# A change to a kernel

A Trainium2 kernel in raw Bass. Each change is traced through the code before it is run; then its result is given, and at the end why.

## The inputs

From the reference program:

~~~python
kernel_name = 'mk_xattn_seq_d4_seqx_r8_eb9bf3'
~~~

The reference program's inputs, by name, type and shape:

~~~text
x: float32 [8, 100, 256]
ctx_1024: float32 [8, 1444, 128]
pos_1xS: int32 [1, 100]
mask_BxS2_bk0: bool [8, 1444]
mask_BxS_ik0: int32 [8, 100]
L0_xattn_ln_q_g: float32 [256]
L0_xattn_ln_q_b: float32 [256]
L0_xattn_Wq: float32 [256, 1024]
L0_xattn_Wkv: float32 [128, 2048]
L0_xattn_Wo: float32 [1024, 256]
L0_xattn_attn_gate: float32 [1]
L0_xattn_ln_ff_g: float32 [256]
L0_xattn_ln_ff_b: float32 [256]
L0_xattn_W1: float32 [256, 1024]
L0_xattn_W2: float32 [1024, 256]
L0_xattn_ff_gate: float32 [1]
L1_xattn_ln_in_w: float32 [256]
L1_xattn_ln_post_attn_w: float32 [256]
L1_xattn_ln_post_cross_w: float32 [256]
L1_xattn_v_qkv: float32 [256, 768]
L1_xattn_l_qkv: float32 [256, 768]
L1_xattn_v_dense: float32 [256, 256]
L1_xattn_l_dense: float32 [256, 256]
L1_xattn_cq_w: float32 [256, 128]
L1_xattn_ckv_w: float32 [128, 256]
L1_xattn_cdense_w: float32 [128, 256]
L1_xattn_v_gate: float32 [256, 688]
L1_xattn_v_up: float32 [256, 688]
L1_xattn_v_down: float32 [688, 256]
L1_xattn_l_gate: float32 [256, 688]
L1_xattn_l_up: float32 [256, 688]
L1_xattn_l_down: float32 [688, 256]
L2_xattn_W_mem: float32 [256, 128]
L2_xattn_W_gate: float32 [256, 512]
L2_xattn_b_gate: float32 [256]
L2_xattn_norm_w: float32 [256]
L3_xattn_W_mem: float32 [256, 128]
L3_xattn_W_gate: float32 [256, 512]
L3_xattn_b_gate: float32 [256]
L3_xattn_norm_w: float32 [256]
~~~

## The kernel

This version passes the check below. Parts that the changes do not touch are left out, as marked.

~~~python
import numpy as np
import concourse.bass as bass
from concourse import mybir
from contextlib import ExitStack
FP32 = mybir.dt.float32
FP32R = mybir.dt.float32r
U8 = mybir.dt.uint8
I32 = mybir.dt.int32
ALU = mybir.AluOpType
ACT = mybir.ActivationFunctionType
AX = mybir.AxisListType
P = 128
B, S, D = 8, 100, 256
T = B * S
HALF = T // 2
C = D // P
SK, DM = 1444, 128
HEADS = 16
DH0 = 64
F0 = 1024
HD1, CHD1 = 16, 8
FF1 = 688
FC1 = -(-FF1 // P)
BIG = 3.0e38
FMAX = 3.4e38
CHUNKS = 12
FULL = 10
TAIL = (SK - FULL * P) // 2
assert FULL * P + 2 * TAIL == SK
def chunk_rows(c):
    return P if c < FULL else TAIL
def chunk_start(c):
    return c * P if c < FULL else FULL * P + (c - FULL) * TAIL
PIECES = [(0, 512), (512, 1024), (1024, SK)]
WIDE = dict(groups=[[128] * 4, [128] * 3, [128] * 3, [128, 128, 64]],
            q_pieces=[(0, 3), (3, 6), (6, 8), (8, 11), (11, 14), (14, 16)],
            tiles=[[c] for c in range(CHUNKS)], ring=3, item_slots=10, rb_slot=8)
NARROW = dict(groups=[[S]], q_pieces=[(0, 1)],
              tiles=[[0, 1, 2, 3], [4, 5, 6, 7], [8, 9], [10, 11]], ring=2, item_slots=3, rb_slot=3)
ATTS = [dict(WIDE, kind=0, c_pieces=2), dict(WIDE, kind=1, c_pieces=1),
        dict(NARROW, kind=2, c_pieces=1), dict(NARROW, kind=3, c_pieces=1)]
def head_at(n):
    return 2 * n if n < HEADS // 2 else 2 * n - HEADS + 1
LEAD = 1024
def batch_counts(a):
    nu = sum(len(g) for g in a["groups"])
    ng, nt, nq = len(a["groups"]), len(a["tiles"]), len(a["q_pieces"])
    return dict(raw_t=16, raw_n=32, raw_m=16 if a["kind"] == 0 else 0, q_in=16,
                t_hi=1, n_hi=1, t_lo=1, n_lo=1, bias=1 if a["kind"] == 0 else 0,
                qbd=1 if a["kind"] == 1 else 0, q_mm=nq, q_hi=nq, q_lo=nq,
                s_mm=3 * nu, s_neg=3 * nu, nmax=nu, p_exp=nu, rden=nu, diag=nu,
                t_mm=ng * nt, pt_hi=ng * nt, pt_lo=ng * nt, pv_mm=ng * nt,
                rb_mm=ng, rb_sb=ng, o_ev=ng, c_mm=a["c_pieces"], c_ev=a["c_pieces"])
COUNTS = [batch_counts(a) for a in ATTS]
STARTED_BY = dict(sync=["raw_t", "raw_n", "raw_m", "q_in"],
# ... lines 56 to 59 left out
def build_layers(nc, ins, out):
    ctx = ExitStack()
    with ctx:
        def sb(name, shape, dt=FP32):
            return ctx.enter_context(nc.sbuf_tensor(name, shape, dt))
        def sem(name):
            return ctx.enter_context(nc.semaphore(name))
# ... lines 67 to 95 left out
        ps = ctx.enter_context(nc.psum_tensor("ps", [P, 8, 512], FP32))
# ... lines 97 to 100 left out
        outT = work[:, 1536:3136]
# ... lines 102 to 126 left out
        wv0 = watt[:, 1024:2048]
        wck = watt[:, 2048:2176]
        wcv = watt[:, 2176:2304]
        wcvh = watt[:, 0:2048].rearrange("p (h n) -> p h n", h=HEADS)
        wmem = watt[:, 0:256].rearrange("p (c n) -> p c n", c=C)
        wmemT = watt[:, 256:512]
        wgate = watt[:, 512:1536].rearrange("p (c n) -> p c n", c=4)
        big8 = big[:, :].rearrange("p (c t) -> p c t", c=8)
# ... lines 135 to 140 left out
        cT = big[:, T:2 * T]
        qbd1 = big[:, 4 * T:6 * T]
        hexp = big[:, 0:12 * HALF].rearrange("p (e c t) -> p e c t", e=2, c=FC1)
        mc = big[:, 0:2 * T].rearrange("p (c t) -> p c t", c=C)
# ... lines 145 to 154 left out
        VEC = {n: k for k, n in enumerate(
            ["ln_q_g", "ln_q_b", "ln_ff_g", "ln_ff_b", "ln_in", "ln_cross", "ln_post", "n2", "n3", "b2", "b3"])}
        def vcol(name, c):
            return vec[:, 2 * VEC[name] + c:2 * VEC[name] + c + 1]
        A = {n: sem(n) for names in STARTED_BY.values() for n in names}
# ... lines 160 to 182 left out
        DENSE = ["q0", "o0", "f1", "f2", "qk", "rt", "vt", "d1", "cq", "cd", "gu", "dn", "g2", "g3"]
# ... lines 184 to 216 left out
        def at(l, name, i, j, k=0):
            n = COUNTS[l][name]
            return i * (2 * n) + (base[l][name] + j * n + k)
        def done(l, name):
            return base[l + 1][name]
        def wait(eng, l, name, i, j, k=0):
            eng.wait_ge(A[name], at(l, name, i, j, k))
        def carry_wait(eng, name):
            eng.sem_inc(passed[name], 1)
        def next_batch(i, j):
            return i, j + 1
        def plan(a, k, nxt):
            groups = a["groups"]
            last = k == len(groups) - 1
            if last and not nxt:
                return []
            ng = 0 if last else k + 1
            items = [("q", x) for x in range(len(a["q_pieces"]))] if last else []
            items += [("s", ng, u, j) for u in range(len(groups[ng])) for j in range(3)]
            n = len(items)
            return [(m * a["item_slots"] // n, it) for m, it in enumerate(items)]
        def unit_index(a, g, u):
            return sum(len(x) for x in a["groups"][:g]) + u
        def unit_col(a, g, u):
            return sum(sum(x) for x in a["groups"][:g]) + sum(a["groups"][g][:u])
        def slot_of(a, g, u, j):
            odd = (g if len(a["groups"]) > 1 else j) % 2
            return 4 * odd + u
        def q_cols(a, x):
            h0, h1 = a["q_pieces"][x]
            return h0 * S, h1 * S
        def q_need(a, col):
            return next(x + 1 for x in range(len(a["q_pieces"])) if q_cols(a, x)[1] >= min(col, q_cols(a, len(a["q_pieces"]) - 1)[1]))
        def s_cols(a):
            return P if a["kind"] < 2 else S
        block = ctx.enter_context(nc.Block())
        @block.sync
        def _(sp):
# ... lines 255 to 257 left out
            for dst, src in [(vec[:, :], ins["vec"]), (ident[:, :], ins["ident"]),
# ... lines 259 to 261 left out
                             (tt_i, ins["tt"].partition_broadcast(P))]:
                sp.dma_start(dst, src).then_inc(load_consts, 16)
            sp.dma_start(wq, ins["wq"]).then_inc(load_w0, 16)
            sp.dma_start(wk0, ins["wk0"]).then_inc(load_w0, 16)
            sp.dma_start(wv0, ins["wv0"]).then_inc(load_w0, 16)
            def attention_loads(l):
                a = ATTS[l]
                with sp.Fori(0, B // 2) as i:
                    for j in range(2):
# ... lines 271 to 280 left out
                        if l == 0:
                            sp.dma_start(qb[:, j, :].rearrange("p (c t) -> p c t", c=8),
                                         big8[:, :, bass.ds(b * S, S)]).then_inc(A["q_in"], 16)
                        elif l == 1:
                            sp.dma_start(qb[:, j, 0:S], cq[:, bass.ds(b * S, S)]).then_inc(A["q_in"], 16)
                        else:
                            sp.dma_start(qb[:, j, 0:2 * S].rearrange("p (c t) -> p c t", c=C),
                                         x[:, :, bass.ds(b * S, S)]).then_inc(A["q_in"], 16)
                        if l == 0:
                            wait(sp, l, "bias", i, j - 1, 1)
# ... lines 291 to 312 left out
            sp.dma_start(causal, ins["causal"]).then_inc(load_rot, 16)
            sp.wait_ge(A["c_mm"], done(0, "c_mm"))
            sp.dma_start(wck, ins["wck"]).then_inc(load_w1att, 16)
            sp.dma_start(wcv, ins["wcv"]).then_inc(load_w1att, 16)
# ... lines 317 to 321 left out
            with sp.Fori(0, B // 2) as i:
                for j in range(2):
                    b = sp.snap(i * 2 + j)
                    sp.wait_ge(sa_ctt, i * 2 + (LEAD + j - 1))
                    carry_wait(sp, "loads")
                    sp.dma_start(qkb[:, j, :, :], qk[:, :, bass.ds(b * S, S)]).then_inc(sa_in[j], 16)
                    sp.dma_start(vb[:, j, :], vtok[:, bass.ds(b, 1), :].rearrange("p o d -> p (o d)"))\
                      .then_inc(sa_in[j], 16)
# ... lines 330 to 358 left out
        def _(pe):
# ... lines 360 to 362 left out
            def bank(t, m):
                return ps[:, 4 * t + m % 4, 0:HALF]
            def half(ap, t):
                return ap[:, t * HALF:(t + 1) * HALF]
# ... lines 367 to 382 left out
            def dense(name, tiles, operands, ready):
                for t in range(2):
                    ready(t)
                    for m in range(tiles):
                        if m >= 4:
                            pe.wait_ge(ev[name], t * tiles + m - 3)
                        ops = operands(t, m)
                        rows = ops[0][0].shape[1]
                        for n, (w, v) in enumerate(ops):
                            last = pe.matmul(bank(t, m)[0:rows, :], w, v, start=n == 0, stop=n == len(ops) - 1)
                        last.then_inc(mm[name], 1)
            def attention(l):
                a = ATTS[l]
                groups, tiles, ring = a["groups"], a["tiles"], a["ring"]
                nu = sum(len(g) for g in groups)
                nq, nt, ngr = len(a["q_pieces"]), len(tiles), len(groups)
                def q_piece(i, j, xq):
                    p = j % 2
                    c0, c1 = q_cols(a, xq)
                    if xq < 3:
                        wait(pe, l, "s_neg", i, j - 1, 3 * nu - 3 + xq + 1)
                    else:
                        wait(pe, l, "q_lo", i, j, xq - 2)
                    if l == 1:
                        wait(pe, l, "qbd", i, j, 1)
                    elif xq == 0:
                        wait(pe, l, "q_in", i, j, 16)
                    dst = ps[:, xq % 3, :]
                    if l == 0:
                        h0, h1 = a["q_pieces"][xq]
                        for n in range(h0, h1):
                            h = head_at(n)
                            r = DH0 * (h % 2)
                            last = pe.matmul(dst[:, (n - h0) * S:(n - h0 + 1) * S], wk0[r:r + DH0, h // 2, :],
                                             qb[r:r + DH0, p, (h // 2) * S:(h // 2 + 1) * S], start=True, stop=True)
                    elif l == 1:
                        last = pe.matmul(dst[:, 0:c1 - c0], wck, qbd1[:, c0:c1], start=True, stop=True)
                    else:
                        for c in range(C):
                            last = pe.matmul(dst[:, 0:S], wmem[:, c, :], qb[:, p, c * S:(c + 1) * S],
                                             start=c == 0, stop=c == C - 1)
                    last.then_inc(A["q_mm"], 1)
                def s_piece(i, j, g, u, jj):
                    p = j % 2
                    n = 3 * unit_index(a, g, u) + jj
                    col = unit_col(a, g, u)
                    m = s_cols(a)
                    if jj == 0:
                        wait(pe, l, "q_lo", i, j, q_need(a, col + m))
                    if n == 0:
                        wait(pe, l, "t_lo", i, j, 1)
                    if n < 3:
                        if nq == 1 and n > 0:
                            wait(pe, l, "s_neg", i, j - 1, 3 * nu - 3 + n + 1)
                        else:
                            wait(pe, l, "q_lo", i, j, nq if nq == 1 else nq - 3 + n + 1)
                    else:
                        wait(pe, l, "s_neg", i, j, n - 2)
                    k0, k1 = PIECES[jj]
                    dst = ps[0:m, jj, 0:k1 - k0]
                    for r, (w, v) in enumerate([(qhi, thi), (qhi, tlo), (qlo, thi)]):
                        last = pe.matmul(dst, w[:, p, col:col + m], v[:, p, k0:k1], start=r == 0, stop=r == 2)
                    last.then_inc(A["s_mm"], 1)
                def t_tile(i, j, k, c):
                    tt = k * nt + c
                    if c == 0:
                        wait(pe, l, "p_exp", i, j, unit_index(a, k, len(groups[k]) - 1) + 1)
                    wait(pe, l, "pt_lo", i, j, tt - ring + 1)
                    dst = ps[:, 3 + tt % ring, :]
                    off = 0
                    for ch in tiles[c]:
                        kr, ks = chunk_rows(ch), chunk_start(ch)
                        for u, rows in enumerate(groups[k]):
                            src = wide[0:rows, slot_of(a, k, u, j), ks:ks + kr]
                            last = pe.transpose(dst[0:kr, off:off + rows], src, ident[0:rows, 0:rows])
                            off += rows
                    last.then_inc(A["t_mm"], 1)
                def pv_tile(i, j, k, c):
                    p = j % 2
                    tt = k * nt + c
                    if c == 0:
                        wait(pe, l, "n_lo", i, j, 1)
                        wait(pe, l, "o_ev", i, j, k)
                    wait(pe, l, "pt_lo", i, j, tt + 1)
                    w = sum(groups[k])
                    for n, ch in enumerate(tiles[c]):
                        kr = chunk_rows(ch)
                        for r, (lh, rh) in enumerate([(nhi, pthi), (nhi, ptlo), (nlo, pthi)]):
                            last = pe.matmul(ps[:, 6, 0:w], lh[0:kr, p, ch, :],
                                             rh[0:kr, tt % ring, n * w:(n + 1) * w],
                                             start=ch == 0 and r == 0, stop=ch == CHUNKS - 1 and r == 2)
                    last.then_inc(A["pv_mm"], 1)
                def rb(i, j, k):
                    wait(pe, l, "diag", i, j, unit_index(a, k, len(groups[k]) - 1) + 1)
                    if k == 0:
                        wait(pe, l, "c_ev", i, j, 0)
                    else:
                        wait(pe, l, "rb_sb", i, j, k)
                    off = 0
                    for u, rows in enumerate(groups[k]):
                        last = pe.matmul(ps[:, 7, off:off + rows], ones[0:rows, :], diag[0:rows, u, 0:rows],
                                         start=True, stop=True)
                        off += rows
                    last.then_inc(A["rb_mm"], 1)
                def c_stage(i, j):
                    wait(pe, l, "o_ev", i, j, ngr)
                    for xc_ in range(a["c_pieces"]):
                        if xc_ == 0:
                            wait(pe, l, "rb_sb", i, j, ngr)
                        else:
                            wait(pe, l, "c_ev", i, j, xc_)
                        if l == 0:
                            for h in range(8 * xc_, 8 * xc_ + 8):
                                r, c = DH0 * (h % 2), (h // 2 - 4 * xc_) * S
                                n = next(n for n in range(HEADS) if head_at(n) == h)
                                last = pe.matmul(ps[r:r + DH0, 7, c:c + S], wv0[:, h * DH0:(h + 1) * DH0],
                                                 outT[:, n * S:(n + 1) * S], start=True, stop=True)
                        elif l == 1:
                            for h in range(HEADS):
                                last = pe.matmul(ps[:, 7, 0:S], wcvh[:, h, :], outT[:, h * S:(h + 1) * S],
                                                 start=h == 0, stop=h == HEADS - 1)
                        else:
                            for c in range(C):
                                last = pe.matmul(ps[:, 7, c * S:(c + 1) * S], wmemT[:, c * P:(c + 1) * P],
                                                 outT[:, 0:S], start=True, stop=True)
                        last.then_inc(A["c_mm"], 1)
                def item(i, j, it):
                    if it[0] == "q":
                        q_piece(i, j, it[1])
                    else:
                        s_piece(i, j, *it[1:])
                def step(i, j, k, nxt):
                    last = k == ngr - 1
                    items = plan(a, k, nxt)
                    for s in range(nt + 2):
                        if s < nt:
                            t_tile(i, j, k, s)
                        for at_slot, it in items:
                            if at_slot == s:
                                item(*(next_batch(i, j) if last else (i, j)), it)
                        if s >= 2:
                            pv_tile(i, j, k, s - 2)
                        if s == a["rb_slot"]:
                            rb(i, j, k)
                    if last:
                        c_stage(i, j)
                for xq in range(nq):
                    q_piece(0, 0, xq)
                for u in range(len(groups[0])):
                    for jj in range(3):
                        s_piece(0, 0, 0, u, jj)
                with pe.Fori(0, B // 2 - 1) as i:
                    for j in range(2):
                        for k in range(ngr):
                            step(i, j, k, True)
                for j in range(2):
                    for k in range(ngr):
                        step(B // 2 - 1, j, k, j == 0)
            pe.wait_ge(pos_ok, 5)
            for n in range(2):
                last = pe.matmul(ps[:, 7, n * S:(n + 1) * S], postab[:, n * P:(n + 1) * P], onehot, start=True, stop=True)
            last.then_inc(cossin_mm, 1)
            norm(0, True)
            def ready(t):
                pe.wait_ge(norm_ok, 2 * t + 2)
                if t == 0:
                    pe.wait_ge(load_w0, 48)
                    pe.wait_ge(cossin_ok, 1)
# ... lines 551 to 553 left out
            def ready(t):
                pe.wait_ge(A["c_ev"], done(0, "c_ev"))
                pe.wait_ge(load_wo, 16)
            dense("o0", 2, lambda t, m: [(wo[:, c, m * P:(m + 1) * P], half(big8[:, c, :], t)) for c in range(8)], ready)
            norm(1, True)
            def ready(t):
                pe.wait_ge(norm_ok, 4 + 2 * t + 2)
                pe.wait_ge(load_w12, 32)
            dense("f1", 8, lambda t, m: [(w1[:, c, m * P:(m + 1) * P], half(xn[:, c, :], t)) for c in range(C)], ready)
            def ready(t):
                pe.wait_ge(ev["f1"], 8 * t + 8)
            dense("f2", 2, lambda t, m: [(w2[:, c, m * P:(m + 1) * P], half(big8[:, c, :], t)) for c in range(8)], ready)
            norm(2, False)
            def experts(w, t, m, n=P):
                return [(w[:, e, c, m * P:m * P + n], half(xe[:, e, c, :], t)) for e in range(2) for c in range(C)]
            def ready(t):
                pe.wait_ge(xe_l, t + 1)
                pe.wait_ge(load_qkv, 48)
# ... lines 572 to 580 left out
            def ready(t):
                pe.wait_ge(ev["vt"], 4 * t + 4)
                pe.wait_ge(load_rot, 32)
            dense("rt", 4, lambda t, m: [(rot, half(qk[:, m, :], t))], ready)
            def sa_scores(i, j):
                p = j % 2
                pe.wait_ge(sa_kbd, i * 2 + (LEAD + j + 1))
                for n in range(4):
                    pe.wait_ge(sa_m, i * 8 + (LEAD + 4 * (j - 1) + n + 1))
                    last = pe.matmul(ps[0:S, n, 0:4 * S], qkb[:, p, n // 2, :], kbd[:, p, 4 * n:4 * n + 4, :],
                                     start=True, stop=True)
                    last.then_inc(sa_s, 1)
# ... lines 593 to 620 left out
            def ready(t):
                pe.wait_ge(xe_l, 2 + t + 1)
                pe.wait_ge(load_d1, 32)
            dense("d1", 2, lambda t, m: experts(wdn1, t, m), ready)
            norm(3, False)
            def ready(t):
                pe.wait_ge(norm_ok, 12 + 2 * t + 2)
# ... lines 628 to 632 left out
            def ready(t):
                pe.wait_ge(A["c_ev"], done(1, "c_ev"))
                pe.wait_ge(load_cd, 16)
            dense("cd", 2, lambda t, m: [(wcd[:, m * P:(m + 1) * P], half(cT, t))], ready)
# ... lines 637 to 662 left out
            for l in (2, 3):
# ... lines 664 to 670 left out
                def ready(t):
                    pe.wait_ge(A["c_ev"], done(l, "c_ev"))
                dense(name, 2, lambda t, m: [(wgate[:, n, m * P:(m + 1) * P], half((x if n < 2 else mc)[:, n % 2, :], t))
                                             for n in range(4)], ready)
                norm(l + 3, False)
        @block.scalar
        def _(act):
# ... lines 678 to 682 left out
            def bank(t, m):
                return ps[:, 4 * t + m % 4, 0:HALF]
            def tok(ap, t):
                return ap[:, :, t * HALF:(t + 1) * HALF]
# ... lines 687 to 700 left out
            def x_ready(n, t):
                if n == 2:
                    act.wait_ge(ev["f2"], 2 * t + 2)
                elif n == 3:
                    act.wait_ge(ev["d1"], 2 * t + 2)
                elif n == 4:
                    act.wait_ge(ev["cd"], 2 * t + 2)
                else:
                    act.wait_ge(fuse, 4 * (n - 5) + 2 * t + 2)
            def attention(l):
                a = ATTS[l]
                groups, tiles, ring = a["groups"], a["tiles"], a["ring"]
                nt, ngr = len(tiles), len(groups)
                scale = 1.0 if l < 2 else D ** -0.5
                def q_hi(i, j, xq):
                    wait(act, l, "q_mm", i, j, xq + 1)
                    c0, c1 = q_cols(a, xq)
                    act.activation(qhi[:, j % 2, c0:c1], ps[:, xq % 3, 0:c1 - c0], ACT.Copy, scale=scale)\
                       .then_inc(A["q_hi"], 1)
                def p_exp(i, j, g, u):
                    s = slot_of(a, g, u, j)
                    m = s_cols(a)
                    wait(act, l, "nmax", i, j, unit_index(a, g, u) + 1)
                    act.activation(wide[0:m, s, :], wide[0:m, s, :], ACT.Exp, bias=negmax[0:m, s:s + 1], scale=-1.0,
                                   accum_out=den[0:m, s:s + 1]).then_inc(A["p_exp"], 1)
                def pt_hi(i, j, k, c):
                    tt = k * nt + c
                    kr = chunk_rows(tiles[c][0])
                    w = sum(groups[k]) * len(tiles[c])
                    wait(act, l, "pv_mm", i, j, tt - ring + 1)
                    wait(act, l, "t_mm", i, j, tt + 1)
                    act.activation(pthi[0:kr, tt % ring, 0:w], ps[0:kr, 3 + tt % ring, 0:w], ACT.Copy)\
                       .then_inc(A["pt_hi"], 1)
                def rb_out(i, j, k):
                    g_par = (k if ngr > 1 else j) % 2
                    w = sum(groups[k])
                    wait(act, l, "o_ev", i, j, k - 1)
                    wait(act, l, "rb_mm", i, j, k + 1)
                    act.activation(rbc[:, g_par, 0:w], ps[:, 7, 0:w], ACT.Copy).then_inc(A["rb_sb"], 1)
                def c_out(i, j):
                    b = i * 2 + j
                    for xq in range(a["c_pieces"]):
                        wait(act, l, "c_mm", i, j, xq + 1)
                        if l == 0:
                            dst, w = big8[:, 4 * xq:4 * xq + 4, bass.ds(b * S, S)], 4
                        elif l == 1:
                            dst, w = cT[:, bass.ds(b * S, S)].unsqueeze(1), 1
                        else:
                            dst, w = mc[:, :, bass.ds(b * S, S)], 2
                        act.activation(dst, ps[:, 7, 0:w * S].rearrange("p (c t) -> p c t", c=w), ACT.Copy)\
                           .then_inc(A["c_ev"], 1)
                def step(i, j, k, nxt):
                    last = k == ngr - 1
                    items = plan(a, k, nxt)
                    bi = next_batch(i, j) if last else (i, j)
                    for s in range(nt + 2):
                        if s < nt:
                            pt_hi(i, j, k, s)
                        for at_slot, it in items:
                            if at_slot == s and it[0] == "q":
                                q_hi(*bi, it[1])
                        for at_slot, it in items:
                            if at_slot == s - 1 and it[0] == "s" and it[3] == 2:
                                p_exp(*bi, it[1], it[2])
                        if s == a["rb_slot"] + 1:
                            rb_out(i, j, k)
                    if last:
                        c_out(i, j)
                for xq in range(len(a["q_pieces"])):
                    q_hi(0, 0, xq)
                for u in range(len(groups[0])):
                    p_exp(0, 0, 0, u)
                with act.Fori(0, B // 2 - 1) as i:
                    for j in range(2):
                        for k in range(ngr):
                            step(i, j, k, True)
                for j in range(2):
                    for k in range(ngr):
                        step(B // 2 - 1, j, k, j == 0)
            act.wait_ge(load_consts, 16 * 8)
            act.activation(tgate[:, :], tgate[:, :], ACT.Tanh).then_inc(gates_ok, 1)
            act.wait_ge(consts, 1)
            norm(0, True, eps5)
            act.wait_ge(consts, 2)
            for t in range(2):
                for m in range(8):
                    act.wait_ge(mm["q0"], 8 * t + m + 1)
                    act.activation(big8[:, m, t * HALF:(t + 1) * HALF], bank(t, m), ACT.Copy, scale=DH0 ** -0.5)\
                       .then_inc(ev["q0"], 1)
            attention(0)
            norm(1, True, eps5)
            for t in range(2):
                for m in range(8):
                    act.wait_ge(mm["f1"], 8 * t + m + 1)
                    act.activation(big8[:, m, t * HALF:(t + 1) * HALF], bank(t, m), ACT.Gelu).then_inc(ev["f1"], 1)
            norm(2, False, eps6)
            for t in range(2):
                for m in range(4):
                    act.wait_ge(mm["qk"], 4 * t + m + 1)
                    act.activation(qk[:, m, t * HALF:(t + 1) * HALF], bank(t, m), ACT.Copy).then_inc(ev["qk"], 1)
            for b in range(B):
                act.wait_ge(mm["vt"], b + 1)
                act.activation(vtok[:, b, :], ps[0:S, b, 0:D], ACT.Copy).then_inc(ev["vt"], 1)
            def sa_exp(i, j):
                act.wait_ge(sa_sub, i * 2 + (LEAD + j + 1))
                act.activation(sself[:, :, :], sself[:, :, :], ACT.Exp).then_inc(sa_e, 1)
            def sa_rest(i, j):
                for n in range(4):
                    act.wait_ge(sa_t, i * 8 + (4 * j + n + 1))
                    act.activation(ptself[:, 4 * n:4 * n + 4, :], ps[0:S, 4 + n % 2, 0:4 * S]
                                   .rearrange("p (h q) -> p h q", h=4), ACT.Copy).then_inc(sa_pt, 1)
                act.wait_ge(sa_ctt, i * 2 + (LEAD + j + 1))
                act.activation(ctxT[:, :, bass.ds((i * 2 + j) * S, S)],
                               ps[:, 7, 0:2 * S].rearrange("p (c t) -> p c t", c=C), ACT.Copy).then_inc(sa_out, 1)
            with act.Fori(0, B // 2) as i:
                for j in range(2):
# ... lines 817 to 843 left out
        def _(dve):
# ... lines 845 to 849 left out
            def chain(ins):
                steps[0] += 1
                ins.then_inc(norm_step, 1)
                dve.wait_ge(norm_step, steps[0])
            def bank(t, m):
                return ps[:, 4 * t + m % 4, 0:HALF]
            def tok(ap, t):
                return ap[:, :, t * HALF:(t + 1) * HALF]
            def both(ap):
                return ap.unsqueeze(1).to_broadcast([P, C, HALF])
            def norm(n, centre, g, bvec, dst=xn):
                if centre:
                    for t in range(2):
# ... lines 863 to 877 left out
            def residual(name, gcol=None):
                for t in range(2):
                    for m in range(C):
                        dve.wait_ge(mm[name], 2 * t + m + 1)
                        xs = x[:, m, t * HALF:(t + 1) * HALF]
                        if gcol is None:
                            dve.tensor_tensor(xs, bank(t, m), xs, ALU.add).then_inc(ev[name], 1)
                        else:
                            dve.scalar_tensor_tensor(xs, bank(t, m), tgate[:, gcol:gcol + 1], xs, ALU.mult, ALU.add)\
                               .then_inc(ev[name], 1)
            def expert_tokens(n, src, src_ready):
                for t in range(2):
                    src_ready(t)
                    dve.tensor_tensor(tok(xe[:, 0, :, :], t), tok(src, t), both(vm[:, t * HALF:(t + 1) * HALF]), ALU.mult)\
                       .then_inc(xe_v, 1)
            def attention(l):
                a = ATTS[l]
                groups, tiles, ring = a["groups"], a["tiles"], a["ring"]
# ... lines 896 to 898 left out
                def t_hi(i, j):
                    wait(dve, l, "s_mm", i, j - 1, 0)
                    wait(dve, l, "raw_t", i, j, 16)
                    dve.tensor_copy(thi[:, j % 2, :], raw[:, 0:SK]).then_inc(A["t_hi"], 1)
                def n_hi(i, j):
                    wait(dve, l, "pv_mm", i, j - 1, 0)
                    wait(dve, l, "raw_n", i, j, 32)
                    dve.tensor_copy(nhi[:, j % 2, :, :], raw.rearrange("p (c d) -> p c d", c=CHUNKS)).then_inc(A["n_hi"], 1)
                def make_bias(i, j):
                    if l == 0:
                        wait(dve, l, "raw_m", i, j, 16)
                        dve.tensor_scalar(bias[:, j % 2, :], mask_u8, BIG, -BIG, ALU.mult, ALU.add)\
                           .then_inc(A["bias"], 1)
                def q_lo(i, j, xq):
                    c0, c1 = q_cols(a, xq)
                    wait(dve, l, "q_hi", i, j, xq + 1)
                    dve.scalar_tensor_tensor(qlo[:, j % 2, c0:c1], ps[:, xq % 3, 0:c1 - c0], scale,
                                             qhi[:, j % 2, c0:c1].bitcast(FP32), ALU.mult, ALU.subtract)\
                       .then_inc(A["q_lo"], 1)
                def s_neg(i, j, g, u, jj):
                    n = 3 * unit_index(a, g, u) + jj
                    s = slot_of(a, g, u, j)
                    m = s_cols(a)
                    k0, k1 = PIECES[jj]
                    if n == 0 and l > 0 and isinstance(i, int) and i == 0:
                        dve.wait_ge(bias_zero, l)
                    if jj == 0 and u == 0:
                        if n == 0 and l == 0:
                            wait(dve, l, "bias", i, j, 1)
                        wait(dve, l, "t_mm", i, j, (g - 1) * nt)
                    wait(dve, l, "s_mm", i, j, n + 1)
                    carry_wait(dve, "scores")
                    dve.tensor_tensor_reduce(out=wide[0:m, s, k0:k1], in0=ps[0:m, jj, 0:k1 - k0],
                                             in1=bias[0:m, j % 2 if l == 0 else 0, k0:k1], scale=-1.0, scalar=FMAX,
                                             op0=ALU.add, op1=ALU.min, accum_out=negmin3[0:m, s, jj:jj + 1])\
                       .then_inc(A["s_neg"], 1)
                def nmax(i, j, g, u):
                    s = slot_of(a, g, u, j)
                    m = s_cols(a)
                    wait(dve, l, "s_neg", i, j, 3 * unit_index(a, g, u) + 3)
                    dve.tensor_reduce(negmax[0:m, s:s + 1], negmin3[0:m, s, :], AX.X, ALU.min).then_inc(A["nmax"], 1)
                def rden(i, j, g, u):
                    s = slot_of(a, g, u, j)
                    m = s_cols(a)
                    wait(dve, l, "p_exp", i, j, unit_index(a, g, u) + 1)
                    dve.reciprocal(rdn[0:m, s:s + 1], den[0:m, s:s + 1]).then_inc(A["rden"], 1)
                def pt_lo(i, j, k, c):
                    tt = k * nt + c
                    kr = chunk_rows(tiles[c][0])
                    w = sum(groups[k]) * len(tiles[c])
                    wait(dve, l, "pt_hi", i, j, tt + 1)
                    dve.tensor_tensor(ptlo[0:kr, tt % ring, 0:w], ps[0:kr, 3 + tt % ring, 0:w],
                                      pthi[0:kr, tt % ring, 0:w].bitcast(FP32), ALU.subtract).then_inc(A["pt_lo"], 1)
                def o_ev(i, j, k):
                    g_par = (k if ngr > 1 else j) % 2
                    w = sum(groups[k])
                    c0 = unit_col(a, k, 0)
                    if k == 0:
                        wait(dve, l, "c_mm", i, j, 0)
                    wait(dve, l, "rb_sb", i, j, k + 1)
                    wait(dve, l, "pv_mm", i, j, (k + 1) * nt)
                    dve.tensor_tensor(outT[:, c0:c0 + w], ps[:, 6, 0:w], rbc[:, g_par, 0:w], ALU.mult)\
                       .then_inc(A["o_ev"], 1)
                def step(i, j, k, nxt):
                    last = k == ngr - 1
                    items = plan(a, k, nxt)
                    bi = next_batch(i, j) if last else (i, j)
                    nb = next_batch(i, j)
                    for s in range(nt + 2):
                        for at_slot, it in items:
                            if at_slot == s:
                                if it[0] == "q":
                                    q_lo(*bi, it[1])
                                else:
                                    s_neg(*bi, *it[1:])
                                    if it[3] == 2:
                                        nmax(*bi, it[1], it[2])
                        if s < nt:
                            pt_lo(i, j, k, s)
                        for at_slot, it in items:
                            if at_slot == s - 2 and it[0] == "s" and it[3] == 2:
                                rden(*bi, it[1], it[2])
                        if nxt and ngr > 1:
                            if k == 0 and s == 3:
                                t_hi(*nb)
                            if k == 1 and s == 3:
                                n_hi(*nb)
                            if k == 1 and s == 6:
                                make_bias(*nb)
                    for at_slot, it in items:
                        if at_slot > nt - 1 and it[0] == "s" and it[3] == 2:
                            rden(*bi, it[1], it[2])
                    o_ev(i, j, k)
                def step_narrow(i, j, nxt):
                    nb = next_batch(i, j)
                    if nxt:
                        t_hi(*nb)
                    step(i, j, 0, nxt)
                    if nxt:
                        n_hi(*nb)
# ... lines 999 to 1032 left out
            for t in range(2):
                for m in range(4):
# ... lines 1035 to 1046 left out
                    if m < 2:
                        chain(dve.tensor_tensor(q4, q4, r4, ALU.add))
                        dve.tensor_scalar(q4, q4, HD1 ** -0.5, None, ALU.mult).then_inc(rope, 1)
                    else:
                        dve.tensor_tensor(q4, q4, r4, ALU.add).then_inc(rope, 1)
            def sa_soft(i, j):
                for n in range(4):
# ... lines 1054 to 1056 left out
                    dve.tensor_tensor(sself[:, 4 * n:4 * n + 4, :],
                                      ps[0:S, n, 0:4 * S].rearrange("p (h q) -> p h q", h=4),
                                      causal.unsqueeze(1).to_broadcast([S, 4, S]), ALU.add).then_inc(sa_m, 1)
                dve.wait_ge(sa_m, i * 8 + (LEAD + 4 * j + 4))
                dve.tensor_reduce(smax, sself[:, :, :], AX.X, ALU.max).then_inc(sa_x, 1)
# ... lines 1062 to 1064 left out
            def sa_norm(i, j):
                dve.wait_ge(sa_e, i * 2 + (LEAD + j + 1))
                dve.tensor_reduce(ssum, sself[:, :, :], AX.X, ALU.add).then_inc(sa_den, 1)
                dve.wait_ge(sa_den, i * 4 + (LEAD + 2 * j + 1))
                dve.reciprocal(srec, ssum).then_inc(sa_den, 1)
                dve.wait_ge(sa_den, i * 4 + (LEAD + 2 * j + 2))
                dve.wait_ge(sa_ctt, i * 2 + (LEAD + j))
                dve.wait_ge(sa_c, i * 2 + (j + 1))
                dve.tensor_tensor(ctok.rearrange("p (h d) -> p h d", h=HEADS),
                                  ps[0:S, 6, 0:D].rearrange("p (h d) -> p h d", h=HEADS),
                                  srec.unsqueeze(2).to_broadcast([S, HEADS, HD1]), ALU.mult).then_inc(sa_ct, 1)
# ... lines 1076 to 1115 left out
        def _(pool):
# ... lines 1117 to 1134 left out
            pool.wait_ge(pos_ok, 4)
            pool.tensor_scalar(onehot, pos_f[0:S, :], vec[0:S, 22:23], None, ALU.is_equal).then_inc(pos_ok, 1)
            pool.tensor_scalar(tt_one.rearrange("p b s -> p (b s)"), tt_i, 1.0, None, ALU.is_equal).then_inc(vm_step, 1)
            pool.wait_ge(vm_step, 1)
            pool.tensor_tensor(vm[:, :].rearrange("p (b s) -> p b s", b=B)[:, :, 0:S - 1],
                               tt_one[:, :, 0:S - 1], tt_one[:, :, 1:S], ALU.mult).then_inc(consts, 1)
            def tok(ap, t):
                return ap[:, :, t * HALF:(t + 1) * HALF]
            def expert_tokens(n, src):
                for t in range(2):
                    pool.wait_ge(xe_v, 2 * n + t + 1)
                    pool.tensor_tensor(tok(xe[:, 1, :, :], t), tok(src, t), tok(xe[:, 0, :, :], t), ALU.subtract)\
                        .then_inc(xe_l, 1)
            def attention(l):
# ... lines 1149 to 1151 left out
                def t_lo(i, j):
                    wait(pool, l, "t_hi", i, j, 1)
                    pool.tensor_tensor(tlo[:, j % 2, :], raw[:, 0:SK], thi[:, j % 2, :].bitcast(FP32), ALU.subtract)\
                        .then_inc(A["t_lo"], 1)
                def n_lo(i, j):
                    wait(pool, l, "n_hi", i, j, 1)
                    pool.tensor_tensor(nlo[:, j % 2, :, :], raw.rearrange("p (c d) -> p c d", c=CHUNKS),
                                       nhi[:, j % 2, :, :].bitcast(FP32), ALU.subtract).then_inc(A["n_lo"], 1)
                def make_qbd(i, j):
                    if l == 1:
                        wait(pool, l, "q_mm", i, j, 0)
                        wait(pool, l, "q_in", i, j, 16)
                        pool.tensor_tensor(qbd1.rearrange("p (h q) -> p h q", h=HEADS),
                                           qb[:, j % 2, 0:S].unsqueeze(1).to_broadcast([P, HEADS, S]),
                                           hmask16[:, :].unsqueeze(2).to_broadcast([P, HEADS, S]), ALU.mult)\
                            .then_inc(A["qbd"], 1)
                def make_diag(i, j, g, u):
                    s = slot_of(a, g, u, j)
                    m = s_cols(a)
                    if u == 0:
                        wait(pool, l, "rb_mm", i, j, g)
                    wait(pool, l, "rden", i, j, unit_index(a, g, u) + 1)
                    pool.tensor_tensor(diag[0:m, u, 0:m], ident[0:m, 0:m], rdn[0:m, s:s + 1].to_broadcast([m, m]),
                                       ALU.mult).then_inc(A["diag"], 1)
                def step(i, j, k, nxt):
                    last = k == ngr - 1
                    if nxt and k == 0:
                        t_lo(*next_batch(i, j))
                    if nxt and k == 2:
                        make_qbd(*next_batch(i, j))
                    for _, it in plan(a, k, nxt):
                        if it[0] == "s" and it[3] == 2:
                            make_diag(*(next_batch(i, j) if last else (i, j)), it[1], it[2])
                    if nxt and k == min(1, ngr - 1):
                        n_lo(*next_batch(i, j))
                make_qbd(0, 0)
                t_lo(0, 0)
                n_lo(0, 0)
# ... lines 1190 to 1200 left out
            def make_kbd(i, j):
                pool.wait_ge(sa_in[j], i * 32 + 32)
                for c in range(C):
                    ins_ = pool.tensor_tensor(kbd[:, j, 8 * c:8 * c + 8, :],
                                              qkb[:, j, 2 + c, :].unsqueeze(1).to_broadcast([P, 8, S]),
                                              hmask8[:, :].unsqueeze(2).to_broadcast([P, 8, S]), ALU.mult)
                ins_.then_inc(sa_kbd, 1)
# ... lines 1208 to 1214 left out
            pool.tensor_copy(watt[:, 0:16 * (P + CHD1)].rearrange("p (h n) -> p h n", h=HEADS)[:, :, 0:CHD1],
                             wcv.rearrange("p (h d) -> p h d", h=HEADS)).then_inc(wcv_ok, 1)
            pool.wait_ge(ev["cq"], 2)
            pool.memset(bias[:, 0, :], 0.0).then_inc(bias_zero, 1)
# ... lines 1219 to 1240 left out
def _columns(v):
    return v.reshape(C, P).T
def _chunks(w):
    return w.reshape(-1, P, w.shape[1]).transpose(1, 0, 2)
# ... lines 1245 to 1257 left out
def kernel(**inputs):
# ... lines 1259 to 1281 left out
        wmemT=np.stack([g[f"L{n}_xattn_W_mem"].T for n in (2, 3)]),
# ... lines 1283 to 1286 left out
    for n, v in arrays.items():
        maps["in_" + n] = np.ascontiguousarray(v)
        aps[n] = nc.dram_tensor("in_" + n, v.shape, mybir.dt.from_np(v.dtype), kind="ExternalInput").ap()
    out = nc.dram_tensor("out_xT", (P, C, T), FP32, kind="ExternalOutput").ap()
# ... lines 1291 to 1295 left out
~~~

## The check

Each version is built for the chip and then run in the instruction-level simulator with its race detector on. The run must end, and the outputs must be finite and agree with the reference within bounds. A version can fail by a data race, a semaphore race, a deadlock, NaN or inf, wrong values, a read of memory that it has not written, or a refusal by the build. The simulator fills memory that was never written with NaN and refuses most reads of bytes that still belong to an earlier tile.

## Change 1, to the kernel above

~~~diff
--- before.py
+++ after.py
@@ -34,9 +34,9 @@
 PIECES = [(0, 512), (512, 1024), (1024, SK)]
 WIDE = dict(groups=[[128] * 4, [128] * 3, [128] * 3, [128, 128, 64]],
             q_pieces=[(0, 3), (3, 6), (6, 8), (8, 11), (11, 14), (14, 16)],
-            tiles=[[c] for c in range(CHUNKS)], ring=3, item_slots=10, rb_slot=8)
+            tiles=[[c] for c in range(CHUNKS)], ring=3, item_slots=8, c_slot=3, rb_slot=8)
 NARROW = dict(groups=[[S]], q_pieces=[(0, 1)],
-              tiles=[[0, 1, 2, 3], [4, 5, 6, 7], [8, 9], [10, 11]], ring=2, item_slots=3, rb_slot=3)
+              tiles=[[0, 1, 2, 3], [4, 5, 6, 7], [8, 9], [10, 11]], ring=2, item_slots=3, c_slot=1, rb_slot=3)
 ATTS = [dict(WIDE, kind=0, c_pieces=2), dict(WIDE, kind=1, c_pieces=1),
         dict(NARROW, kind=2, c_pieces=1), dict(NARROW, kind=3, c_pieces=1)]
 def head_at(n):
@@ -228,11 +228,13 @@
         def plan(a, k, nxt):
             groups = a["groups"]
             last = k == len(groups) - 1
-            if last and not nxt:
-                return []
             ng = 0 if last else k + 1
-            items = [("q", x) for x in range(len(a["q_pieces"]))] if last else []
-            items += [("s", ng, u, j) for u in range(len(groups[ng])) for j in range(3)]
+            items = [("s", ng, u, j) for u in range(len(groups[ng])) for j in range(3)] if nxt or not last else []
+            q_items = [("q", x) for x in range(len(a["q_pieces"]))] if nxt else []
+            if last and len(groups) == 1:
+                items = q_items + items
+            elif k == len(groups) - 2:
+                items += q_items
             n = len(items)
             return [(m * a["item_slots"] // n, it) for m, it in enumerate(items)]
         def unit_index(a, g, u):
@@ -484,34 +486,33 @@
                                          start=True, stop=True)
                         off += rows
                     last.then_inc(A["rb_mm"], 1)
-                def c_stage(i, j):
-                    wait(pe, l, "o_ev", i, j, ngr)
-                    for xc_ in range(a["c_pieces"]):
-                        if xc_ == 0:
-                            wait(pe, l, "rb_sb", i, j, ngr)
-                        else:
-                            wait(pe, l, "c_ev", i, j, xc_)
-                        if l == 0:
-                            for h in range(8 * xc_, 8 * xc_ + 8):
-                                r, c = DH0 * (h % 2), (h // 2 - 4 * xc_) * S
-                                n = next(n for n in range(HEADS) if head_at(n) == h)
-                                last = pe.matmul(ps[r:r + DH0, 7, c:c + S], wv0[:, h * DH0:(h + 1) * DH0],
-                                                 outT[:, n * S:(n + 1) * S], start=True, stop=True)
-                        elif l == 1:
-                            for h in range(HEADS):
-                                last = pe.matmul(ps[:, 7, 0:S], wcvh[:, h, :], outT[:, h * S:(h + 1) * S],
-                                                 start=h == 0, stop=h == HEADS - 1)
-                        else:
-                            for c in range(C):
-                                last = pe.matmul(ps[:, 7, c * S:(c + 1) * S], wmemT[:, c * P:(c + 1) * P],
-                                                 outT[:, 0:S], start=True, stop=True)
-                        last.then_inc(A["c_mm"], 1)
+                def c_piece(i, j, xq):
+                    if xq == 0:
+                        wait(pe, l, "o_ev", i, j, ngr)
+                        wait(pe, l, "rb_sb", i, j, ngr)
+                    else:
+                        wait(pe, l, "c_ev", i, j, xq)
+                    if l == 0:
+                        for h in range(8 * xq, 8 * xq + 8):
+                            r, c = DH0 * (h % 2), (h // 2 - 4 * xq) * S
+                            n = next(n for n in range(HEADS) if head_at(n) == h)
+                            last = pe.matmul(ps[r:r + DH0, 7, c:c + S], wv0[:, h * DH0:(h + 1) * DH0],
+                                             outT[:, n * S:(n + 1) * S], start=True, stop=True)
+                    elif l == 1:
+                        for h in range(HEADS):
+                            last = pe.matmul(ps[:, 7, 0:S], wcvh[:, h, :], outT[:, h * S:(h + 1) * S],
+                                             start=h == 0, stop=h == HEADS - 1)
+                    else:
+                        for c in range(C):
+                            last = pe.matmul(ps[:, 7, c * S:(c + 1) * S], wmemT[:, c * P:(c + 1) * P],
+                                             outT[:, 0:S], start=True, stop=True)
+                    last.then_inc(A["c_mm"], 1)
                 def item(i, j, it):
                     if it[0] == "q":
                         q_piece(i, j, it[1])
                     else:
                         s_piece(i, j, *it[1:])
-                def step(i, j, k, nxt):
+                def step(i, j, k, nxt, before=None):
                     last = k == ngr - 1
                     items = plan(a, k, nxt)
                     for s in range(nt + 2):
@@ -519,25 +520,31 @@
                             t_tile(i, j, k, s)
                         for at_slot, it in items:
                             if at_slot == s:
-                                item(*(next_batch(i, j) if last else (i, j)), it)
+                                item(*(next_batch(i, j) if last or it[0] == "q" else (i, j)), it)
                         if s >= 2:
                             pv_tile(i, j, k, s - 2)
+                        if before is not None and s - a["c_slot"] in range(a["c_pieces"]):
+                            c_piece(*before, s - a["c_slot"])
                         if s == a["rb_slot"]:
                             rb(i, j, k)
-                    if last:
-                        c_stage(i, j)
                 for xq in range(nq):
                     q_piece(0, 0, xq)
                 for u in range(len(groups[0])):
                     for jj in range(3):
                         s_piece(0, 0, 0, u, jj)
+                step(0, 0, 0, True)
                 with pe.Fori(0, B // 2 - 1) as i:
                     for j in range(2):
-                        for k in range(ngr):
+                        for k in range(1, ngr):
                             step(i, j, k, True)
+                        step(i, j + 1, 0, True, before=(i, j))
                 for j in range(2):
-                    for k in range(ngr):
+                    for k in range(1, ngr):
                         step(B // 2 - 1, j, k, j == 0)
+                    if j == 0:
+                        step(B // 2 - 1, 1, 0, False, before=(B // 2 - 1, 0))
+                for xq in range(a["c_pieces"]):
+                    c_piece(B // 2 - 1, 1, xq)
             pe.wait_ge(pos_ok, 5)
             for n in range(2):
                 last = pe.matmul(ps[:, 7, n * S:(n + 1) * S], postab[:, n * P:(n + 1) * P], onehot, start=True, stop=True)
@@ -737,19 +744,18 @@
                     wait(act, l, "o_ev", i, j, k - 1)
                     wait(act, l, "rb_mm", i, j, k + 1)
                     act.activation(rbc[:, g_par, 0:w], ps[:, 7, 0:w], ACT.Copy).then_inc(A["rb_sb"], 1)
-                def c_out(i, j):
+                def c_out(i, j, xq):
                     b = i * 2 + j
-                    for xq in range(a["c_pieces"]):
-                        wait(act, l, "c_mm", i, j, xq + 1)
-                        if l == 0:
-                            dst, w = big8[:, 4 * xq:4 * xq + 4, bass.ds(b * S, S)], 4
-                        elif l == 1:
-                            dst, w = cT[:, bass.ds(b * S, S)].unsqueeze(1), 1
-                        else:
-                            dst, w = mc[:, :, bass.ds(b * S, S)], 2
-                        act.activation(dst, ps[:, 7, 0:w * S].rearrange("p (c t) -> p c t", c=w), ACT.Copy)\
-                           .then_inc(A["c_ev"], 1)
-                def step(i, j, k, nxt):
+                    wait(act, l, "c_mm", i, j, xq + 1)
+                    if l == 0:
+                        dst, w = big8[:, 4 * xq:4 * xq + 4, bass.ds(b * S, S)], 4
+                    elif l == 1:
+                        dst, w = cT[:, bass.ds(b * S, S)].unsqueeze(1), 1
+                    else:
+                        dst, w = mc[:, :, bass.ds(b * S, S)], 2
+                    act.activation(dst, ps[:, 7, 0:w * S].rearrange("p (c t) -> p c t", c=w), ACT.Copy)\
+                       .then_inc(A["c_ev"], 1)
+                def step(i, j, k, nxt, before=None):
                     last = k == ngr - 1
                     items = plan(a, k, nxt)
                     bi = next_batch(i, j) if last else (i, j)
@@ -758,25 +764,31 @@
                             pt_hi(i, j, k, s)
                         for at_slot, it in items:
                             if at_slot == s and it[0] == "q":
-                                q_hi(*bi, it[1])
+                                q_hi(*next_batch(i, j), it[1])
                         for at_slot, it in items:
                             if at_slot == s - 1 and it[0] == "s" and it[3] == 2:
                                 p_exp(*bi, it[1], it[2])
+                        if before is not None and s - a["c_slot"] in range(a["c_pieces"]):
+                            c_out(*before, s - a["c_slot"])
                         if s == a["rb_slot"] + 1:
                             rb_out(i, j, k)
-                    if last:
-                        c_out(i, j)
                 for xq in range(len(a["q_pieces"])):
                     q_hi(0, 0, xq)
                 for u in range(len(groups[0])):
                     p_exp(0, 0, 0, u)
+                step(0, 0, 0, True)
                 with act.Fori(0, B // 2 - 1) as i:
                     for j in range(2):
-                        for k in range(ngr):
+                        for k in range(1, ngr):
                             step(i, j, k, True)
+                        step(i, j + 1, 0, True, before=(i, j))
                 for j in range(2):
-                    for k in range(ngr):
+                    for k in range(1, ngr):
                         step(B // 2 - 1, j, k, j == 0)
+                    if j == 0:
+                        step(B // 2 - 1, 1, 0, False, before=(B // 2 - 1, 0))
+                for xq in range(a["c_pieces"]):
+                    c_out(B // 2 - 1, 1, xq)
             act.wait_ge(load_consts, 16 * 8)
             act.activation(tgate[:, :], tgate[:, :], ACT.Tanh).then_inc(gates_ok, 1)
             act.wait_ge(consts, 1)
@@ -968,7 +980,7 @@
                         for at_slot, it in items:
                             if at_slot == s:
                                 if it[0] == "q":
-                                    q_lo(*bi, it[1])
+                                    q_lo(*nb, it[1])
                                 else:
                                     s_neg(*bi, *it[1:])
                                     if it[3] == 2:
@@ -1177,7 +1189,7 @@
                     last = k == ngr - 1
                     if nxt and k == 0:
                         t_lo(*next_batch(i, j))
-                    if nxt and k == 2:
+                    if nxt and k == 1:
                         make_qbd(*next_batch(i, j))
                     for _, it in plan(a, k, nxt):
                         if it[0] == "s" and it[3] == 2:
~~~

### Trace

1. Hunks, in order.
- `WIDE`: `item_slots` 10→8, new `c_slot=3`. `NARROW`: `c_slot=1`.
- `plan`: for four groups the six q items move from k=3 to k=2, after the s items. For one group they stay in front.
- PE: `c_stage` becomes `c_piece(i, j, xq)` (bank 7, `outT`, `c_mm`), run inside the next batch's k=0 step. The loops are rotated by one k=0 step. q items always target `next_batch`.
- ACT: `c_out` takes `xq` (bank 7 to `big8`/`cT`/`mc`, `c_ev`), with the same rotation.
- DVE: `q_lo(*nb, ...)`. Pool: `make_qbd` at k==1 (`qbd1`, `qbd`).

2. Does `plan` still give every item once, on all engines? WIDE has 4+3+3+3=13 units, so 39 s items.
- k=0 and k=1: 9 items each. k=2: 9 s + 6 q = 15. k=3: 12 s of the next group 0.
- nxt False: k=2 gives 9 s, k=3 gives an empty list, and the comprehension never divides.
- NARROW: `len(groups) - 2` is -1, never k. `q_items + items` gives q,s,s,s at slots 0,0,1,2.

DVE and Pool keep their own loop order over the same plan, and PE, ACT and DVE all use the next batch for q. Counts per batch match `batch_counts`.

3. Is the rotation complete?
- PE runs `step(0, 0, 0, True)`. In the Fori, i=0..2, j=0 runs k=1..3 of batch 2i, then step (i,1,0) with before (i,0).
- j=1 runs k=1..3, then step (i,2,0). The last trip i=2, j=1 gives (2,2), batch 6, with before batch 5.
- The tail runs (3,0,1..3), then (3,1,0) with before batch 6, then (3,1,1..3), then the pieces of batch 7.
- NARROW has an empty `range(1, 1)`, so k=0 steps cover batches 0, 1..6 and 7.

All c pieces appear once. ACT has the same sequence.

4. Do indices with j=2 or 3 stay right? `at` gives `i * (2 * n) + (base + j * n + k)`, so j=2 equals (i+1, 0). Buffers use `j % 2`, giving 0 for 2 and 1 for 3. `slot_of` and `g_par` take the same modulus. `c_out` computes b from `before`, where j is only 0 or 1. In the integer prologue `pt_lo` is waited at base-2. The base is left out, but the register form used that same base-2 constant.

5. q pieces in k=2, with slot m*8//15: s items get 0,0,1,1,2,2,3,3,4; q0 4; q1,q2 5; q3,q4 6; q5 7. Can q0..q2 overwrite banks 0..2 while scores are read? For xq<3, `wait(pe, l, "s_neg", i, j - 1, 3 * nu - 3 + xq + 1)` asks for 37, 38, 39 of the current batch, which are the last scores in banks 0, 1, 2. They are issued in this same step before q. q3 to q5 wait `q_lo` 1, 2, 3. Next step's score n<3 waits `q_lo` 4, 5, 6, the last q users of those banks. The banks are ordered.

6. Are `qhi` and `qlo` overwritten early? The next batch uses the other parity. That half was read by the batch before the current one, whose `s_mm` are covered by the current batch's `s_neg` count, waited on before `q_mm`. The current batch's group-3 scores read the current parity. No conflict.

7. Could k=2 deadlock? Slot 4:
- PE: `t_tile` 4 needs `pt_lo` through tile 1. s8 needs `s_neg` through index 36 (slot 3). Then q0.
- ACT: `pt_hi(4)` needs `pv_mm` through tile 1, issued at s=3. Then `q_hi(0)`, then `p_exp`.
- DVE: `s_neg`, `nmax`, `q_lo(0)`, then `pt_lo(4)`.

PE at slot 5 needs `s_neg` 39, which DVE issues before `q_lo(0)`. Slot 6 has q3 and q4 needing `q_lo` 1 and 2, made by DVE at slots 4 and 5. Slot 7 has q5 needing `q_lo` 3, from slot 5. No backward edge closes a cycle.

8. Did the early q lose an input? For l=0 the PE still waits `q_in` at xq 0. The SP issues the q load before its wait on the previous batch's `bias`, so the later bias work does not hold it. `attention_loads` is partly left out, so its preceding waits are unseen. If the q load follows `raw_n`, it would need this batch's `t_lo`, made in k=0, earlier than either use. Nothing printed makes it wait for the next batch's `n_lo`.

9. `make_qbd` at k==1 writes the single buffer `qbd1`. Who still reads it? The current batch's q pieces, finished in the previous batch's k=2. `wait(pool, l, "q_mm", i, j, 0)` demands all of them. For (0,1) this is 6 counts, met by the PE prologue. PE's q pieces of the next batch wait `qbd`. Pool then makes group-2 diag and `n_lo`, and the q load would have to depend on that `n_lo` to block; see step 8.

10. Removed block: `c_stage` waited `o_ev` ngr, `rb_sb` ngr and `c_ev` xc_. `c_piece` has all three, the first two at xq 0, and PE is in order. Bank 7 then goes rb(k=3), ACT copy, c0, `c_ev`, c1, `c_ev`, rb(0) at s=8. `rb` with k==0 waits `c_ev` (i, j, 0), all pieces of earlier batches. In NARROW the piece is at s=1 and rb at s=3. The bank chain holds.

11. Can `outT` be overwritten before the delayed read? `o_ev` for k=0 of the next batch waits `c_mm` at (i, j, 0), i.e. all earlier pieces. Later groups follow it on DVE behind that wait. That closes the most exposed overlap.

12. Does the delay make a cycle? `c_piece` at s=3 needs `o_ev` of the previous k=3, which DVE issues before entering k=0. It needs `rb_sb` from the ACT step already ended and `pv_mm` already issued. PE's `pv_tile` 0 at s=2 waits that same `o_ev`. ACT at s=3 does `pt_hi(3)` first, and PE's `t_tile` 3 precedes the piece. c1 at s=4 waits c_ev 1, which ACT gives at its s=3. DVE at these slots never waits `c_ev`. For NARROW at s=1, `t_tile` 1 and the slot-1 score wait only on the previous batch. No cycle.

13. Does `c_out` now overwrite a source of a pending load? In l=0 it writes `big8` columns of batch b after b+1 has started. The q load of b reads those columns and was consumed before. Others read different columns. `cT` (T:2T) is disjoint from `qbd1` (4T:6T), and `mc` is not the q source `x`.

14. Slots at 8 instead of 10: 12 s items land in 0..7. `p_exp` is at slot+1 and `rden` at slot+2, at most 9, within nt+2=14 steps. Diag for group 0 completes before the next rb. Reuse of `wide` is still under `t_mm` (g-1)*nt.

15. Weighing: no fault is found. The riskiest access is `o_ev`'s write to `outT` while the previous batch's c pieces are delayed, closed by `wait(dve, l, "c_mm", i, j, 0)`. The residual doubt is the unseen order in `attention_loads`. A pass is expected.

Verdict before the run: it passes the check (chance of passing: 88 in 100).

### Result

The version passed the check.

## Why change 1 passed

A near version deadlocked:

~~~text
DeadlockException: Deadlock detected!
simulate(): machine quiescent with 41 timeline(s) still parked — deadlock:
  core 0 I-114: parked on SemWait { wait: SyncWait { sync_type: semaphore, id: 114, ant_name: Some("n_lo"), wait_mode: sem_ge_reg, wait_value: None, wait_reg: Some("SP_tmp_103") }, receive_overhead_ns: 0 }
  core 0 I-11628: parked on SemWait { wait: SyncWait { sync_type: semaphore, id: 123, ant_name: Some("s_mm"), wait_mode: sem_ge_reg, wait_value: None, wait_reg: Some("DVE_tmp_11625") }, receive_overhead_ns: 11 }
[cut]
~~~

From that version to this one (the hunks that bear on the fault; 3 others are left out):

~~~diff
--- before.py
+++ after.py
@@ -487,26 +487,25 @@
                         off += rows
                     last.then_inc(A["rb_mm"], 1)
-                def c_stage(i, j):
-                    wait(pe, l, "o_ev", i, j, ngr)
-                    for xc_ in range(a["c_pieces"]):
-                        if xc_ == 0:
-                            wait(pe, l, "rb_sb", i, j, ngr)
-                        else:
-                            wait(pe, l, "c_ev", i, j, xc_)
-                        if l == 0:
-                            for h in range(8 * xc_, 8 * xc_ + 8):
-                                r, c = DH0 * (h % 2), (h // 2 - 4 * xc_) * S
-                                n = next(n for n in range(HEADS) if head_at(n) == h)
-                                last = pe.matmul(ps[r:r + DH0, 7, c:c + S], wv0[:, h * DH0:(h + 1) * DH0],
-                                                 outT[:, n * S:(n + 1) * S], start=True, stop=True)
-                        elif l == 1:
-                            for h in range(HEADS):
-                                last = pe.matmul(ps[:, 7, 0:S], wcvh[:, h, :], outT[:, h * S:(h + 1) * S],
-                                                 start=h == 0, stop=h == HEADS - 1)
-                        else:
-                            for c in range(C):
-                                last = pe.matmul(ps[:, 7, c * S:(c + 1) * S], wmemT[:, c * P:(c + 1) * P],
-                                                 outT[:, 0:S], start=True, stop=True)
-                        last.then_inc(A["c_mm"], 1)
+                def c_piece(i, j, xq):
+                    if xq == 0:
+                        wait(pe, l, "o_ev", i, j, ngr)
+                        wait(pe, l, "rb_sb", i, j, ngr)
+                    else:
+                        wait(pe, l, "c_ev", i, j, xq)
+                    if l == 0:
+                        for h in range(8 * xq, 8 * xq + 8):
+                            r, c = DH0 * (h % 2), (h // 2 - 4 * xq) * S
+                            n = next(n for n in range(HEADS) if head_at(n) == h)
+                            last = pe.matmul(ps[r:r + DH0, 7, c:c + S], wv0[:, h * DH0:(h + 1) * DH0],
+                                             outT[:, n * S:(n + 1) * S], start=True, stop=True)
+                    elif l == 1:
+                        for h in range(HEADS):
+                            last = pe.matmul(ps[:, 7, 0:S], wcvh[:, h, :], outT[:, h * S:(h + 1) * S],
+                                             start=h == 0, stop=h == HEADS - 1)
+                    else:
+                        for c in range(C):
+                            last = pe.matmul(ps[:, 7, c * S:(c + 1) * S], wmemT[:, c * P:(c + 1) * P],
+                                             outT[:, 0:S], start=True, stop=True)
+                    last.then_inc(A["c_mm"], 1)
                 def item(i, j, it):
                     if it[0] == "q":
@@ -525,6 +524,6 @@
                         if s >= 2:
                             pv_tile(i, j, k, s - 2)
-                        if s == a["c_slot"] and before is not None:
-                            c_stage(*before)
+                        if before is not None and s - a["c_slot"] in range(a["c_pieces"]):
+                            c_piece(*before, s - a["c_slot"])
                         if s == a["rb_slot"]:
                             rb(i, j, k)
@@ -745,16 +745,15 @@
                     wait(act, l, "rb_mm", i, j, k + 1)
                     act.activation(rbc[:, g_par, 0:w], ps[:, 7, 0:w], ACT.Copy).then_inc(A["rb_sb"], 1)
-                def c_out(i, j):
+                def c_out(i, j, xq):
                     b = i * 2 + j
-                    for xq in range(a["c_pieces"]):
-                        wait(act, l, "c_mm", i, j, xq + 1)
-                        if l == 0:
-                            dst, w = big8[:, 4 * xq:4 * xq + 4, bass.ds(b * S, S)], 4
-                        elif l == 1:
-                            dst, w = cT[:, bass.ds(b * S, S)].unsqueeze(1), 1
-                        else:
-                            dst, w = mc[:, :, bass.ds(b * S, S)], 2
-                        act.activation(dst, ps[:, 7, 0:w * S].rearrange("p (c t) -> p c t", c=w), ACT.Copy)\
-                           .then_inc(A["c_ev"], 1)
+                    wait(act, l, "c_mm", i, j, xq + 1)
+                    if l == 0:
+                        dst, w = big8[:, 4 * xq:4 * xq + 4, bass.ds(b * S, S)], 4
+                    elif l == 1:
+                        dst, w = cT[:, bass.ds(b * S, S)].unsqueeze(1), 1
+                    else:
+                        dst, w = mc[:, :, bass.ds(b * S, S)], 2
+                    act.activation(dst, ps[:, 7, 0:w * S].rearrange("p (c t) -> p c t", c=w), ACT.Copy)\
+                       .then_inc(A["c_ev"], 1)
                 def step(i, j, k, nxt, before=None):
                     last = k == ngr - 1
@@ -770,6 +769,6 @@
                             if at_slot == s - 1 and it[0] == "s" and it[3] == 2:
                                 p_exp(*bi, it[1], it[2])
-                        if s == a["c_slot"] + 1 and before is not None:
-                            c_out(*before)
+                        if before is not None and s - a["c_slot"] in range(a["c_pieces"]):
+                            c_out(*before, s - a["c_slot"])
                         if s == a["rb_slot"] + 1:
                             rb_out(i, j, k)
~~~

The easiest place to break is layer 0, where `c_pieces` is 2 and both pieces share PSUM bank 7. Piece 1 on PE must wait for ACT's first copy: `wait(pe, l, "c_ev", i, j, xq)`. The passing version spreads the pieces with `s - a["c_slot"] in range(a["c_pieces"])` on both engines. PE issues `t_tile` 3 and piece 0 at s=3; ACT runs `pt_hi(3)` and `c_out` 0 at s=3. PE then issues `t_tile` 4 before piece 1 at s=4, and the `c_ev` it waits for needs nothing later from PE.

The near version ran all of `c_stage` at s=3 on PE, but `c_out` at `a["c_slot"] + 1`. Inside `c_stage` PE waited for `c_ev` 1. ACT, at s=4, first met `pt_hi(4)`, waiting for the transpose that PE issues only after `c_stage`. Neither can advance.

The rule comes from the code: each engine's waits follow its program order, so a producer may not sit behind work that the waiter issues later.

The message names DVE parked on `s_mm` and SP on `n_lo`. Likely both are followers: PE's next scores never come, and Pool's later `n_lo` is starved. The PE and ACT waits are not in the visible message. The 3 hunks left out of the diff are not needed for this cycle; they are not run alone.

On a chip. No chip run of this version is shown, and a pass in the simulator leaves that open.

The trace in hindsight. The forecast was right. Step 12 decided it: "c1 at s=4 waits c_ev 1, which ACT gives at its s=3", after `t_tile` 4 has been issued. Steps 10 and 11 closed bank 7 and `outT`.

Step 7 is false in "s8 needs `s_neg` through index 36 (slot 3)". The last score has n=38 and waits for count 36, which n=35 completes; that is list item m=5, at slot 5*8//15 = 2. It also lists a `p_exp` for ACT at slot 4, but the units' last scores (m=2, 5, 8) sit at slots 1, 2 and 4, so `p_exp` runs at s=2, 3 and 5. Its conclusion stands.

Step 8 rested on the left-out part of `attention_loads`, step 9 leaned on it, and step 4 took the counter base as sound from unprinted lines. The pass settles these doubts for the simulator run.

To carry over. When a stage with an internal handshake between two in-order engines is moved into a software-pipelined loop, place each half by slot on both engines, and check that the producer's earlier waits need nothing the waiting engine issues after its own wait.
